# A change to a kernel

A Trainium2 kernel in raw Bass. Each change is traced through the code before it is run; then its result is given, and at the end why.

## The inputs

From the reference program:

~~~python
kernel_name = 'mk_sandwich_d1_jaxref_r8_60c4e7'
~~~

The reference program's inputs, by name, type and shape:

~~~text
L0_attn_x: float32 [2, 1024, 128]
L0_attn_Wq: float32 [128, 1024]
L0_attn_Wk: float32 [128, 1024]
L0_attn_Wv: float32 [128, 1024]
L0_attn_Wo: float32 [1024, 128]
L0_attn_bo: float32 [128]
L0_attn_rel_pos_bias: float32 [16, 128]
L0_ffn_Wfc_s: float32 [128, 512]
L0_ffn_bfc_s: float32 [512]
L0_ffn_Wproj_s: float32 [512, 128]
L0_ffn_bproj_s: float32 [128]
L0_ffn_Wr: float32 [128, 8]
L0_ffn_Wfc: float32 [8, 128, 512]
L0_ffn_bfc: float32 [8, 512]
L0_ffn_Wproj: float32 [8, 512, 128]
L0_ffn_bproj: float32 [8, 128]
~~~

## The kernel

This version passes the check below. Parts that the changes do not touch are left out, as marked.

~~~python
from contextlib import ExitStack
import concourse.bass as bass
from concourse import mybir
def transformer_block(
    nc: bass.Bass,
    x: bass.AP,
    Wq: bass.AP,
    Wk: bass.AP,
    Wv: bass.AP,
    Wo: bass.AP,
    bo: bass.AP,
    rel_pos_bias: bass.AP,
    Wfc_s: bass.AP,
    bfc_s: bass.AP,
    Wproj_s: bass.AP,
    bproj_s: bass.AP,
    Wr: bass.AP,
    Wfc: bass.AP,
    bfc: bass.AP,
    Wproj: bass.AP,
    bproj: bass.AP,
    out: bass.AP,
):
    f32 = mybir.dt.float32
    f32r = mybir.dt.float32r
    ALU = mybir.AluOpType
    ACT = mybir.ActivationFunctionType
    AX = mybir.AxisListType.X
    P = 128
    B, T, D = x.shape
    H, R = rel_pos_bias.shape
    HD = Wq.shape[1]
    DH = HD // H
    NB = B * T // P
    QB = T // P
    GELU_EARLY = 1
    HI_BY_ACT = 3
    S = B * QB
    CH = 4
    W = CH * P
    NC = QB // CH
    E = Wr.shape[1]
    NE = E + 1
    HID = Wfc_s.shape[1]
    HB = HID // P
    NCH = NB // CH
    EPS = 1e-5
    MASKED = 1e30
    SCALE = -1.0 / DH
    assert (P, D, R, DH, B, NC) == (128, 128, 128, 64, 2, 2)
    LAG_PE = 2
    LAG_ACT = 2
    LAG_DVE = 2
    GROUPS = [1 if i < CH else 2 for i in range(QB)]
    G_UNIT = sum(GROUPS)
    G_HEAD = B * G_UNIT
    def group_of(s, g):
        return (s // QB) * G_UNIT + sum(GROUPS[: s % QB]) + g
    PV_SLOT = {}
    WO_SLOT = {}
    PV0 = [7, 8, 9, 9]
    PV1 = [11, 11, 11, 11, 13, 13, 13, 13]
    WO = [11, 15]
    QK = [0, 1]
# ... lines 65 to 69 left out
    QK_SLOT = {QK[0]: (0, 1, 0), QK[1]: (0, 1, 1), QB + QK[0]: (1, 0, 0), QB + QK[1]: (1, 0, 1)}
    TAIL = max(WO_SLOT) + 1
    NORMS = ([(0, CH * c) for c in range(NCH)] + [(n, QB * b) for b in range(B) for n in (1, 2)]
             + [(3, CH * c) for c in range(NCH)])
    norms_to = lambda n, lo: NORMS.index((n, lo)) + 1
    SHARED_USE = sorted([(s, "qk", n, b, half) for s, (n, b, half) in QK_SLOT.items()]
                        + [(s % S, "wo", -(s // S), b, c) for s, (b, c) in WO_SLOT.items()])
    assert len({u[0] for u in SHARED_USE}) == len(SHARED_USE)
    N_TURN = H * 2 * P // W
    v_dram = nc.dram_tensor("v_scratch", (B * T, HD), f32, kind="Internal").ap()
    gate_dram = nc.dram_tensor("gate_scratch", (E, B * T), f32, kind="Internal").ap()
    bias_dram = nc.dram_tensor("bias_scratch", (H, 3 * P), f32, kind="Internal").ap()
    ctx = ExitStack()
    with ctx:
        def sb(name, shape, dt=f32):
            return ctx.enter_context(nc.sbuf_tensor(name, shape, dt))
        def pb(name, shape):
            return ctx.enter_context(nc.psum_tensor(name, shape, f32))
        def sem(name):
            return ctx.enter_context(nc.semaphore(name))
# ... lines 90 to 120 left out
        var_eps = sb("var_eps", [P, NB])
        std = sb("std", [P, NB])
        newton = sb("newton", [P, NB])
        rstd = sb("rstd", [P, NB])
        wv_hi = pT_hi[1][:, 0:2, :].rearrange("p a b -> p (a b)")
        wv_lo = pT_lo[1][:, 0:2, :].rearrange("p a b -> p (a b)")
# ... lines 127 to 158 left out
        def scores_at(i):
            return P if i == CH else 0
        def scores_of(i):
            return score_ps[:, i * W:(i + 1) * W] if i < CH else score_ps[:, (i % 2) * T + scores_at(i):(i % 2 + 1) * T]
        def scores_before(i):
            banks_of = lambda j: {j} if j < CH else {2 * (j % 2), 2 * (j % 2) + 1}
            return max(j for j in range(i - QB, i) if banks_of(j % QB) & banks_of(i)) + 1
# ... lines 166 to 194 left out
        v_evac_dve = sem("v_evac_dve")
        v_stored = [sem(f"v_stored{r}") for r in range(4)]
        zeros_ready = sem("zeros_ready")
        wqk_hi_done = sem("wqk_hi_done")
# ... lines 199 to 253 left out
        def _(sp):
# ... lines 255 to 265 left out
            def store_v(t):
                sp.wait_ge(v_evac_act, t + 1)
                sp.wait_ge(v_evac_dve, t + 1)
                sp.dma_start(v_dram[t * P:(t + 1) * P, :], probs[t % 4][:]).then_inc(v_stored[t % 4], 16)
            def load_v(h, b):
                src = bass.AP(v_dram.tensor, h * DH + b * T * HD, [[HD, P], [P * HD, QB], [1, DH]])
                sp.dma_start(v_raw[b][:], src).then_inc(v_loaded[b], 16)
            def place_qk(h, b):
                sp.wait_ge(qk_lo, h * (2 * B) + 2 * b + 2)
                for part in range(2):
                    sp.dma_start(q_hl[b][part * DH:(part + 1) * DH, :].bitcast(f32),
                                 k_hl[b][0:DH, part, :].bitcast(f32)).then_inc(q_copied[b], 16)
                sp.wait_ge(q_copied[b], h * 32 + 32)
                sp.dma_start(k_hl[b][0:DH, :, :].bitcast(f32), k_hl[b][DH:P, :, :].bitcast(f32))\
                  .then_inc(k_copied[b], 16)
            def head(h, last=False):
                if not (isinstance(h, int) and h == 0):
                    sp.wait_ge(v_ready, h * B)
                load_v(h, 1)
                place_qk(h, 1)
                if not last:
                    sp.wait_ge(v_ready, h * B + 1)
                    load_v(h + 1, 0)
                    place_qk(h + 1, 0)
# ... lines 290 to 292 left out
            for r in range(4):
                sp.wait_ge(v_stored[r], 16 * (NB // 4))
            load_v(0, 0)
            head(0)
# ... lines 297 to 299 left out
            def load_expert(i, wf, wp):
                sp.dma_start(wfc_raw[i][:], wf).then_inc(moe_w_loaded[i], 16)
                sp.dma_start(wproj_raw[i][:], wp).then_inc(moe_w_loaded[i], 16)
            load_expert(0, Wfc_s, Wproj_s.rearrange("(k p) n -> p k n", p=P))
            load_expert(1, Wfc[0, :, :], Wproj[0, :, :].rearrange("(k p) n -> p k n", p=P))
            def expert_src(e):
                return (bass.AP(Wfc.tensor, (e - 1) * (D * HID), [[HID, P], [1, HID]]),
                        bass.AP(Wproj.tensor, (e - 1) * (D * HID), [[D, P], [P * D, HB], [1, D]]))
            def reload(e, i):
                sp.wait_ge(wproj_ready, e - 1)
                load_expert(i, *expert_src(e))
            def load_gates(e, i):
                if not (isinstance(e, int) and e <= 2):
                    sp.wait_ge(gated_ready, (e - 1) * NCH)
                sp.dma_start(gate_rows[i], bass.AP(gate_dram.tensor, (e - 1) * (B * T), [[0, P], [1, B * T]]))\
                  .then_inc(gates_loaded[i], 16)
            reload(2, 0)
            sp.wait_ge(gate_T_ready, 1)
            for j in range(CH):
                sp.dma_start(bass.AP(gate_dram.tensor, j * P, [[B * T, E], [W, NCH], [1, P]]),
                             gate_T[j * E:(j + 1) * E, :, :]).then_inc(gates_stored, 16)
            sp.wait_ge(gates_stored, 16 * CH)
            load_gates(1, 1)
            load_gates(2, 0)
            with sp.Fori(3, NE - 1, 2) as e:
                for i in range(2):
                    reload(e + i, 1 - i)
                    load_gates(e + i, 1 - i)
            for c in range(NCH):
                sp.wait_ge(result_ready, c + 1)
                sp.dma_start(out_blocks[:, CH * c:CH * (c + 1), :],
                             normed[:, CH * c:CH * (c + 1), :]).then_inc(result_stored, 16)
            sp.wait_ge(result_stored, 16 * NCH)
        @block.gpsimd
        def _(pool):
            own = [0]
            def then_wait(ins):
                own[0] += 1
                ins.then_inc(pool_done, 1)
                pool.wait_ge(pool_done, own[0])
            then_wait(pool.memset(ident[:], 0.0))
            pool.affine_select(out=ident[:], in_=ident[:], compare_op=ALU.not_equal, fill=1.0, base=0,
                               pattern=[[-1, P]], channel_multiplier=1).then_inc(ident_ready, 1)
            then_wait(pool.memset(exchange[:], 0.0))
            pool.affine_select(out=exchange[:], in_=exchange[:], compare_op=ALU.not_equal, fill=1.0,
                               base=1 - P, pattern=[[1, P]], channel_multiplier=1).then_inc(ident_ready, 1)
            def split_wqk(h):
                pool.sem_inc(pool_passed, 1)
                pool.tensor_copy(wqk_hi, wqk[:, h, :]).then_inc(wqk_hi_done, 1)
                pool.wait_ge(wqk_hi_done, h + 1)
                pool.sem_inc(pool_passed, 1)
                pool.tensor_tensor(wqk_lo, wqk[:, h, :], wqk_hi, ALU.subtract).then_inc(wqk_ready, 1)
            def take_bias(h, b):
                pool.sem_inc(pool_passed, 1)
                pool.tensor_copy(bias_b[b][:], bias_all[:, h, :]).then_inc(bias_ready, 1)
            def zero_pads():
                for c in range(NC):
                    for part in (pT_hi, pT_lo):
                        zero = part[c][:, CH * c + CH - 1, (CH - 2) * P:(CH - 1) * P]
                        pool.tensor_scalar(zero, ident[:], 0.0, None, ALU.mult).then_inc(zeros_ready, 1)
            def split_v(h, b):
                n = h * B + b
                pool.wait_ge(v_loaded[b], h * 16 + 16)
                pool.sem_inc(pool_passed, 1)
                pool.tensor_copy(v_hl[b][:, :, 0:DH], v_raw[b][:]).then_inc(v_hi_done, 1)
                pool.wait_ge(v_hi_done, n + 1)
                pool.tensor_tensor(v_hl[b][:, :, DH:2 * DH], v_raw[b][:], v_hl[b][:, :, 0:DH],
                                   ALU.subtract).then_inc(v_ready, 1)
            def add_head(h, b, c):
                n = h * (B * NC) + b * NC + c
                pool.wait_ge(wo_scaled, n + 1)
                if not (isinstance(n, int) and n == 0):
                    pool.wait_ge(acc_added, n)
                blocks = slice(QB * b + CH * c, QB * b + CH * (c + 1))
                pool.tensor_tensor(acc[:, blocks, :], acc[:, blocks, :],
                                   head_out[c][:].rearrange("p (t d) -> p t d", d=D), ALU.add)\
                    .then_inc(acc_added, 1)
            def slot(h, s, carried, last):
                if carried and s + S in WO_SLOT:
                    add_head(h - 1, *WO_SLOT[s + S])
                if s in WO_SLOT:
                    add_head(h, *WO_SLOT[s])
                if s == 1:
                    if carried:
                        pool.wait_ge(min_ready, h * S)
                    take_bias(h, 1)
                if s == 5:
                    pool.wait_ge(qk_psum, h * (2 * B) + 2 * B)
                    if not last:
                        split_wqk(h + 1)
                    if carried:
                        pool.wait_ge(oT_psum, h * (B * NC))
                    split_v(h, 1)
                if s == QB and not last:
                    pool.wait_ge(min_ready, h * S + QB)
                    take_bias(h + 1, 0)
                if s == QB + 5 and not last:
                    pool.wait_ge(oT_psum, h * (B * NC) + NC)
                    split_v(h + 1, 0)
            pool.wait_ge(wqk_loaded, 32)
            pool.wait_ge(wqk_scaled, 1)
            split_wqk(0)
            pool.wait_ge(wv_hi_done, 1)
            pool.tensor_tensor(wv_lo, wv[:], wv_hi, ALU.subtract).then_inc(wv_split, 1)
            zero_pads()
            pool.dma_start(acc[:], bass.AP(bo.tensor, 0, [[0, P], [0, NB], [1, D]])).then_inc(acc_started, 16)
            pool.dma_start(wr[:], Wr).then_inc(small_loaded, 16)
            for first_row, biases in ((0, bfc_s.rearrange("(k p) -> k p", p=P)),
                                      (HB, bfc.rearrange("e (k p) -> (e k) p", p=P)),
                                      (NE * HB, bproj_s.rearrange("(a n) -> a n", a=1)),
                                      (NE * HB + 1, bproj)):
                pool.dma_start(layer_bias[first_row:first_row + biases.shape[0], :], biases)\
                    .then_inc(small_loaded, 16)
            pool.wait_ge(bias_turned, N_TURN)
            take_bias(0, 0)
            pool.wait_ge(acc_started, 16)
            split_v(0, 0)
            for s in range(S):
                slot(0, s, False, False)
            with pool.Fori(1, H - 1) as h:
                for s in range(S):
                    slot(h, s, True, False)
            for s in range(S):
                slot(H - 1, s, True, True)
            def split_wfc(e, i):
                pool.wait_ge(moe_w_loaded[i], (e - i) * 16 + 32)
                if not (isinstance(e, int) and e < 2):
                    pool.wait_ge(fc_psum, (e - 1) * (NCH * HB))
                pool.sem_inc(pool_passed, 1)
                pool.tensor_copy(wfc_hi[i], wfc_raw[i][:]).then_inc(wfc_hi_done, 1)
                pool.wait_ge(wfc_hi_done, e + 1)
                pool.tensor_tensor(wfc_lo[i], wfc_raw[i][:], wfc_hi[i], ALU.subtract).then_inc(wfc_ready, 1)
            def split_wproj(e, i):
                if not (isinstance(e, int) and e < 2):
                    pool.wait_ge(moe_psum, (e - 1) * NCH)
                pool.sem_inc(pool_passed, 1)
                pool.tensor_copy(wproj_hi[i], wproj_raw[i][:]).then_inc(wproj_hi_done, 1)
                pool.wait_ge(wproj_hi_done, e + 1)
                pool.tensor_tensor(wproj_lo[i], wproj_raw[i][:], wproj_hi[i], ALU.subtract).then_inc(wproj_ready, 1)
            def add_expert(e, c):
                pool.wait_ge(gated_ready, e * NCH + c + 1)
                if not (isinstance(e, int) and e == 1):
                    pool.wait_ge(moe_added, (e - 2) * NCH + c + 1)
                cols = slice(c * W, (c + 1) * W)
                pool.sem_inc(pool_passed, 1)
                pool.tensor_tensor(acc_T[:, cols], acc_T[:, cols], gated[c % 2][:], ALU.add).then_inc(moe_added, 1)
            def expert(e, i):
                split_wfc(e + 1, i)
                add_expert(e, 0)
                split_wproj(e + 1, i)
                for c in range(1, NCH):
                    add_expert(e, c)
            pool.wait_ge(small_loaded, 16 * 5)
            then_wait(pool.tensor_copy(wr_hi, wr[:]))
            pool.tensor_tensor(wr_lo, wr[:], wr_hi, ALU.subtract).then_inc(wr_ready, 1)
            for s in range(S, TAIL):
                if s in WO_SLOT:
                    if WO_SLOT[s] == (B - 1, NC - 1):
                        pool.wait_ge(oT_psum, H * B * NC - 1)
                        split_wfc(0, 0)
                    add_head(H - 1, *WO_SLOT[s])
            split_wproj(0, 0)
            split_wfc(1, 1)
            split_wproj(1, 1)
            expert(1, 0)
            with pool.Fori(2, NE - 2, 2) as e:
                expert(e, 1)
                expert(e + 1, 0)
            for c in range(NCH):
                add_expert(NE - 1, c)
        @block.scalar
        def _(act):
            act.dma_start(rel[:], rel_pos_bias).then_inc(rel_loaded, 16)
            act.dma_start(wqk[:, :, 0:DH], Wq.rearrange("p (h d) -> p h d", h=H)).then_inc(wqk_loaded, 16)
            act.dma_start(wqk[:, :, DH:2 * DH], Wk.rearrange("p (h d) -> p h d", h=H)).then_inc(wqk_loaded, 16)
            act.dma_start(wv[:], Wv).then_inc(wv_loaded, 16)
            def root(n, lo, hi):
                act.wait_ge(var_ready, norms_to(n, lo))
                act.activation(std[:, lo:hi], var_eps[:, lo:hi], ACT.Sqrt).then_inc(std_ready, 1)
            def nT_evac(n, c):
                act.wait_ge(nT_psum, n * NCH + c + 1)
                act.activation(nT_hi[:, c * W:(c + 1) * W], trans_ps[c % 2][:], ACT.Copy)\
                   .then_inc(nT_hi_ready, 1)
            def split_qk_hi(h, b, half):
                act.wait_ge(qk_psum, h * (2 * B) + 2 * b + half + 1)
                if not (isinstance(h, int) and h == 0):
                    act.wait_ge(scores_ready, h * S + QB * b + QB - S)
                act.activation(k_hl[b][:, 0, half * W:(half + 1) * W], shared_ps[:], ACT.Copy).then_inc(qk_hi, 1)
            root(0, CH * 0, CH * 1)
            root(0, CH * 1, CH * 2)
            act.wait_ge(wqk_loaded, 32)
            act.activation(wqk[:, :, 0:DH], wqk[:, :, 0:DH], ACT.Copy, scale=SCALE).then_inc(wqk_scaled, 1)
            root(0, CH * 2, CH * 3)
            root(0, CH * 3, CH * 4)
            act.wait_ge(wv_loaded, 16)
            act.activation(wv_hi, wv[:], ACT.Copy).then_inc(wv_hi_done, 1)
            nT_evac(0, 0)
            nT_evac(0, 1)
            split_qk_hi(0, 0, 0)
            nT_evac(0, 2)
            split_qk_hi(0, 0, 1)
            nT_evac(0, 3)
            bias_flat = bias_all[:].rearrange("p h c -> p (h c)")
            for t in range(NB):
                act.wait_ge(v_psum, 2 * t + 1)
                if t >= 4:
                    act.wait_ge(v_stored[t % 4], 16 * (t // 4))
                act.activation(probs[t % 4][:, 0:W], banks[(2 * t) % 4], ACT.Copy).then_inc(v_evac_act, 1)
                n = t - (NB - N_TURN)
                if n >= 0:
                    act.wait_ge(bias_turn_psum, n + 1)
                    act.activation(bias_flat[:, n * W:(n + 1) * W], trans_ps[n % 2][:], ACT.Copy)\
                       .then_inc(bias_turned, 1)
            for r in range(4):
                act.wait_ge(v_stored[r], 16 * (NB // 4))
            def exp(h, s):
                n = P * (s % QB + 1)
                act.wait_ge(min_ready, h * S + s + 1)
                act.activation(probs[s % 4][:, 0:n], scores_of(s % QB)[:, 0:n], ACT.Exp,
                               bias=row_min[:, s:s + 1], scale=-1.0,
                               accum_out=row_sum[:, s:s + 1]).then_inc(probs_ready, 1)
            def split_hi(h, s):
                b, i = divmod(s, QB)
                c, q = divmod(i, CH)
                u = h * (B * NC) + b * NC + c
                if q == 0 and not (isinstance(u, int) and u < NC):
                    act.wait_ge(oT_psum, u - (NC - 1))
                for g in range(GROUPS[i]):
                    k = group_of(s, g)
                    m = min(CH, i + 1 - CH * g)
                    act.wait_ge(pT_psum, h * G_HEAD + k + 1)
                    act.activation(pT_hi[c][:, CH * g:CH * g + m, q * P:(q + 1) * P],
                                   trans_ps[k % 2][:, 0:m * P].rearrange("p (m q) -> p m q", q=P),
                                   ACT.Copy).then_inc(pT_hi_ready, 1)
            def copy_oT(h, b, c, j0, j1):
                if j1 < CH * (c + 1):
                    return
                act.wait_ge(oT_psum, h * (B * NC) + b * NC + c + 1)
                act.activation(oT[c][:], out_ps[:], ACT.Copy).then_inc(oT_ready, 1)
            def slot(h, s, carried, last):
                if s >= LAG_ACT:
                    split_hi(h, s - LAG_ACT)
                elif carried:
                    split_hi(h - 1, s - LAG_ACT + S)
                exp(h, s)
                if s in PV_SLOT:
                    copy_oT(h, *PV_SLOT[s])
                if carried and s + S in PV_SLOT:
                    copy_oT(h - 1, *PV_SLOT[s + S])
                if s in QK_SLOT:
                    nxt, b, half = QK_SLOT[s]
                    if not (nxt and last):
                        split_qk_hi(h + nxt, b, half)
            for s in range(S):
                slot(0, s, False, False)
            with act.Fori(1, H - 1) as h:
                for s in range(S):
                    slot(h, s, True, False)
            for s in range(S):
                slot(H - 1, s, True, True)
            def normalise_moe_in(b):
                act.wait_ge(offset_ready, b + 1)
                for t in range(QB * b, QB * (b + 1)):
                    act.activation(normed[:, t, :], x_sb[:, t, :], ACT.Identity, bias=offset[:, t:t + 1],
                                   scale=rstd[:, t:t + 1]).then_inc(moe_in_ready, 1)
            for s in range(S, TAIL):
                if s - LAG_ACT < S:
                    split_hi(H - 1, s - LAG_ACT)
                if s in PV_SLOT:
                    if s == max(PV_SLOT):
                        root(1, 0, QB)
                    copy_oT(H - 1, *PV_SLOT[s])
            root(2, 0, QB)
            normalise_moe_in(0)
            for c in range(NC):
                nT_evac(1, c)
            root(1, QB, NB)
            def hidden_units(e, c):
                def high(k):
                    act.wait_ge(hidden_ready, e * (NCH * HB) + c * HB + k + 1)
                    if k == 0 and not (isinstance(e, int) and e == 0 and c < 2):
                        act.wait_ge(moe_psum, e * NCH + c - 1)
                    act.sem_inc(act_passed, 1)
                    act.activation(hidden_hi[c % 2][k], hidden[c % 2][k], ACT.Copy).then_inc(hidden_hi_act, 1)
                for k in range(HB):
                    act.wait_ge(fc_psum, e * (NCH * HB) + c * HB + k + 1)
                    if not (isinstance(e, int) and e == 0 and c < 2):
                        act.wait_ge(hidden_lo_ready, e * (NCH * HB) + (c - 2) * HB + k + 1)
                    act.sem_inc(act_passed, 1)
                    act.activation(hidden[c % 2][k], banks[k], ACT.Gelu_apprx_tanh,
                                   bias=layer_bias_T[:, bass.ds(e * HB + k, 1)]).then_inc(hidden_ready, 1)
                    if 0 < k <= HI_BY_ACT:
                        high(k - 1)
            act.wait_ge(layer_bias_psum, 1)
            act.activation(layer_bias_T[:], shared_ps[:, 0:NE * HB + NE], ACT.Copy).then_inc(layer_bias_ready, 1)
            act.wait_ge(layer_bias_ready, 1)
            if GELU_EARLY:
                hidden_units(0, 0)
            root(2, QB, NB)
            normalise_moe_in(1)
            if not GELU_EARLY:
                hidden_units(0, 0)
            hidden_units(0, 1)
            for c in range(NC, NCH):
                nT_evac(1, c)
            act.wait_ge(logit_ready, 1)
            act.activation(rank[:], logit[:], ACT.Exp).then_inc(exp_ready, 1)
            hidden_units(0, 2)
            hidden_units(0, 3)
            with act.Fori(1, NE) as e:
                for c in range(NCH):
                    hidden_units(e, c)
            for c in range(NCH):
                root(3, CH * c, CH * (c + 1))
        @block.vector
        def _(dve):
            own = [0]
            def then_wait(ins):
                own[0] += 1
                ins.then_inc(dve_done, 1)
                dve.wait_ge(dve_done, own[0])
            dve.memset(bias_line[:, 0:P], 0.0)
            then_wait(dve.memset(bias_line[:, 2 * P:3 * P], MASKED))
            dve.wait_ge(rel_loaded, 16)
            then_wait(dve.tensor_scalar(bias_line[:, P:2 * P], rel[:], rel[:, 0:1], SCALE,
                                        ALU.subtract, ALU.mult))
            def moments(src, lo, hi, first=0):
                for t in range(lo, hi):
                    last = dve.bn_stats(stats[:, t, :], src[:, t - first, :])
                then_wait(last)
                for t in range(lo, hi):
                    last = dve.bn_aggr(mv[:, t, :], stats[:, t, :])
                then_wait(last)
                dve.tensor_scalar(var_eps[:, lo:hi], mv[:, lo:hi, 1], EPS, None, ALU.add).then_inc(var_ready, 1)
            def inverse_std(n, lo, hi):
                r, v, t = rstd[:, lo:hi], var_eps[:, lo:hi], newton[:, lo:hi]
                dve.wait_ge(std_ready, norms_to(n, lo))
                then_wait(dve.reciprocal(r, std[:, lo:hi]))
                then_wait(dve.tensor_tensor(t, r, r, ALU.mult))
                then_wait(dve.scalar_tensor_tensor(out=t, in0=t, scalar=-0.5, in1=v, op0=ALU.mult, op1=ALU.mult))
                then_wait(dve.scalar_tensor_tensor(out=r, in0=t, scalar=1.5, in1=r, op0=ALU.add, op1=ALU.mult))
            def normalise(dst, src, lo, hi, first=0):
                for t in range(lo, hi):
                    last = dve.tensor_scalar(dst[:, t, :], src[:, t - first, :], mv[:, t, 0:1], rstd[:, t:t + 1],
                                             ALU.subtract, ALU.mult)
                return last
            def nT_evac(n, c):
                dve.wait_ge(nT_hi_ready, n * NCH + c + 1)
                dve.tensor_tensor(nT_lo[:, c * W:(c + 1) * W], trans_ps[c % 2][:],
                                  nT_hi[:, c * W:(c + 1) * W], ALU.subtract).then_inc(nT_ready, 1)
            def split_qk_lo(h, b, half):
                cols = slice(half * W, (half + 1) * W)
                dve.wait_ge(qk_hi, h * (2 * B) + 2 * b + half + 1)
                dve.tensor_tensor(k_hl[b][:, 1, cols], shared_ps[:], k_hl[b][:, 0, cols],
                                  ALU.subtract).then_inc(qk_lo, 1)
            for c in range(NCH):
                dve.wait_ge(x_loaded[c], 16)
                moments(x_sb, CH * c, CH * (c + 1))
            for c in range(NCH):
                inverse_std(0, CH * c, CH * (c + 1))
                normalise(normed, x_sb, CH * c, CH * (c + 1)).then_inc(normed_ready, 1)
                if c:
                    nT_evac(0, c - 1)
                if c >= 2:
                    split_qk_lo(0, 0, c - 2)
            nT_evac(0, NCH - 1)
            for t in range(NB):
                dve.wait_ge(v_psum, 2 * t + 2)
                if t >= 4:
                    dve.wait_ge(v_stored[t % 4], 16 * (t // 4))
                dve.tensor_copy(probs[t % 4][:, W:2 * W], banks[(2 * t + 1) % 4]).then_inc(v_evac_dve, 1)
            def row_minimum(h, s):
                b, i = divmod(s, QB)
                ps = scores_of(i)
                n, near = P * (i + 1), min(2 * P, P * (i + 1))
                dve.wait_ge(scores_ready, h * S + s + 1)
                if i == 0:
                    dve.wait_ge(bias_ready, h * B + b + 1)
                start = 3e38
                if i >= 2:
                    dve.tensor_reduce(far_min[:, s:s + 1], ps[:, 0:n - near], AX, ALU.min)\
                       .then_inc(far_ready, 1)
                    dve.wait_ge(far_ready, h * (B * (QB - 2)) + b * (QB - 2) + i - 1)
                    start = far_min[:, s:s + 1]
                dve.sem_inc(dve_passed, 1)
                dve.tensor_tensor_reduce(out=ps[:, n - near:n], in0=ps[:, n - near:n],
                                         in1=bias_b[b][:, 2 * P - near:2 * P], scale=1.0, scalar=start,
                                         op0=ALU.add, op1=ALU.min,
                                         accum_out=row_min[:, s:s + 1]).then_inc(min_ready, 1)
            def split_lo(h, s):
                b, i = divmod(s, QB)
                c, q = divmod(i, CH)
                for g in range(GROUPS[i]):
                    k = group_of(s, g)
                    m = min(CH, i + 1 - CH * g)
                    dst = (slice(None), slice(CH * g, CH * g + m), slice(q * P, (q + 1) * P))
                    dve.wait_ge(pT_hi_ready, h * G_HEAD + k + 1)
                    dve.tensor_tensor(pT_lo[c][dst], trans_ps[k % 2][:, 0:m * P].rearrange("p (m q) -> p m q", q=P),
                                      pT_hi[c][dst], ALU.subtract).then_inc(pT_ready, 1)
            def invert_sums(h, b, c, j0, j1):
                if j0 > 0:
                    return
                s = QB * b + CH * c
                dve.wait_ge(probs_ready, h * S + s + CH)
                dve.reciprocal(row_inv[:, s:s + CH], row_sum[:, s:s + CH]).then_inc(inv_ready, 1)
            def scale_head(h, b, c):
                n = h * (B * NC) + b * NC + c
                dve.wait_ge(wo_psum, n + 1)
                dve.wait_ge(inv_ready, n + 1)
                if not (isinstance(n, int) and n < NC):
                    dve.wait_ge(acc_added, n - (NC - 1))
                blocks = slice(QB * b + CH * c, QB * b + CH * (c + 1))
                dve.tensor_tensor(head_out[c][:].rearrange("p (t d) -> p t d", d=D),
                                  shared_ps[:].rearrange("p (t d) -> p t d", d=D),
                                  row_inv[:, blocks].unsqueeze(2).broadcast_to([P, CH, D]),
                                  ALU.mult).then_inc(wo_scaled, 1)
            def slot(h, s, carried, last):
                row_minimum(h, s)
                if s >= LAG_DVE:
                    split_lo(h, s - LAG_DVE)
                elif carried:
                    split_lo(h - 1, s - LAG_DVE + S)
                for slots, do in ((PV_SLOT, invert_sums), (WO_SLOT, scale_head)):
                    if s in slots:
                        do(h, *slots[s])
                    if carried and s + S in slots:
                        do(h - 1, *slots[s + S])
                if s in QK_SLOT:
                    nxt, b, half = QK_SLOT[s]
                    if not (nxt and last):
                        split_qk_lo(h + nxt, b, half)
            for s in range(S):
                slot(0, s, False, False)
            with dve.Fori(1, H - 1) as h:
                for s in range(S):
                    slot(h, s, True, False)
            for s in range(S):
                slot(H - 1, s, True, True)
            def add_normed(b):
                lo, hi = QB * b, QB * (b + 1)
                inverse_std(1, lo, hi)
                dve.tensor_tensor(shift[:, lo:hi], mv[:, lo:hi, 0], rstd[:, lo:hi], ALU.mult)
                for t in range(lo, hi):
                    last = dve.scalar_tensor_tensor(out=x_sb[:, t, :], in0=acc[:, t, :],
                                                    scalar=rstd[:, t:t + 1], in1=x_sb[:, t, :],
                                                    op0=ALU.mult, op1=ALU.add)
                then_wait(last)
                moments(x_sb, lo, hi)
            def moe_in_scale(b):
                lo, hi = QB * b, QB * (b + 1)
                inverse_std(2, lo, hi)
                dve.scalar_tensor_tensor(out=offset[:, lo:hi], in0=mv[:, lo:hi, 0], scalar=-1.0,
                                         in1=rstd[:, lo:hi], op0=ALU.mult, op1=ALU.mult).then_inc(offset_ready, 1)
            for s in range(S, TAIL):
                if s - LAG_DVE < S:
                    split_lo(H - 1, s - LAG_DVE)
                if s in PV_SLOT:
                    invert_sums(H - 1, *PV_SLOT[s])
                if s == S + LAG_DVE - 1:
                    dve.wait_ge(acc_added, (H - 1) * B * NC + NC)
                    moments(acc, 0, QB)
                if s in WO_SLOT:
                    if s == max(WO_SLOT):
                        add_normed(0)
                    scale_head(H - 1, *WO_SLOT[s])
            moe_in_scale(0)
            dve.wait_ge(acc_added, H * B * NC)
            moments(acc, QB, NB)
            for c in range(NC):
                nT_evac(1, c)
            add_normed(1)
            moe_in_scale(1)
            def split_hidden(e, c):
                for k in range(HB):
                    raw, hi, lo = (a[c % 2][k] for a in (hidden, hidden_hi, hidden_lo))
                    if k == 0 and not (isinstance(e, int) and e == 0 and c < 2):
                        dve.wait_ge(moe_psum, e * NCH + c - 1)
                    if k < HI_BY_ACT:
                        dve.wait_ge(hidden_hi_act, (e * NCH + c) * HI_BY_ACT + k + 1)
                    else:
                        dve.wait_ge(hidden_ready, e * (NCH * HB) + c * HB + k + 1)
                        dve.sem_inc(dve_passed, 1)
                        dve.tensor_copy(hi, raw).then_inc(hidden_hi_dve, 1)
                        dve.wait_ge(hidden_hi_dve, (e * NCH + c) * (HB - HI_BY_ACT) + k - HI_BY_ACT + 1)
                    dve.sem_inc(dve_passed, 1)
                    dve.tensor_tensor(lo, raw, hi, ALU.subtract).then_inc(hidden_lo_ready, 1)
            def gate_expert(e, c, i):
                cols = slice(c * W, (c + 1) * W)
                bias = layer_bias_T[:, bass.ds(NE * HB + e, 1)]
                dve.wait_ge(moe_psum, e * NCH + c + 1)
                if isinstance(e, int) and e == 0:
                    dve.tensor_scalar(acc_T[:, cols], trans_ps[c % 2][:], bias, None, ALU.add)\
                       .then_inc(gated_ready, 1)
                    return
                if c == 0:
                    dve.wait_ge(gates_loaded[i], (e + i) * 8)
                if not (isinstance(e, int) and e == 1 and c < 2):
                    dve.wait_ge(moe_added, (e - 1) * NCH + c - 1)
                dve.sem_inc(dve_passed, 1)
                dve.scalar_tensor_tensor(out=gated[c % 2][:], in0=trans_ps[c % 2][:], scalar=bias,
                                         in1=gate_rows[i][:, cols], op0=ALU.add, op1=ALU.mult)\
                   .then_inc(gated_ready, 1)
            dve.wait_ge(layer_bias_ready, 1)
            split_hidden(0, 0)
            for c in range(NC, NCH):
                nT_evac(1, c)
            split_hidden(0, 1)
            for k in range(E):
                last = dve.memset(order[:, k:k + 1], float(E - k))
            then_wait(last)
            dve.wait_ge(logit_psum, 1)
            parts = out_ps[:, 0:2 * NB * E].rearrange("p (t h e) -> p t h e", h=2, e=E)
            each = lambda a: a.unsqueeze(2).broadcast_to([P, NB, E])
            then_wait(dve.tensor_copy(logit[:], parts[:, :, 1, :]))
            then_wait(dve.tensor_tensor(logit[:], parts[:, :, 0, :], logit[:], ALU.add))
            then_wait(dve.tensor_reduce(top[0][:], logit[:], AX, ALU.max))
            dve.tensor_tensor(logit[:], logit[:], each(top[0][:]), ALU.subtract).then_inc(logit_ready, 1)
            dve.wait_ge(exp_ready, 1)
            prefer = order[:].unsqueeze(1).broadcast_to([P, NB, E])
            for i in range(2):
                then_wait(dve.tensor_reduce(top[i][:], rank[:], AX, ALU.max))
                then_wait(dve.tensor_tensor(pick[i][:], rank[:], each(top[i][:]), ALU.is_equal))
                then_wait(dve.tensor_tensor(pick[i][:], pick[i][:], prefer, ALU.mult))
                then_wait(dve.tensor_reduce(first[:], pick[i][:], AX, ALU.max))
                then_wait(dve.tensor_tensor(pick[i][:], pick[i][:], each(first[:]), ALU.is_equal))
                if i == 0:
                    then_wait(dve.scalar_tensor_tensor(
                        out=rank[:].rearrange("p t e -> p (t e)"), in0=pick[0][:].rearrange("p t e -> p (t e)"),
                        scalar=-2.0, in1=rank[:].rearrange("p t e -> p (t e)"), op0=ALU.mult, op1=ALU.add))
            then_wait(dve.tensor_tensor(first[:], top[0][:], top[1][:], ALU.add))
            then_wait(dve.reciprocal(first[:], first[:]))
            for i in range(2):
                then_wait(dve.tensor_tensor(top[i][:], top[i][:], first[:], ALU.mult))
                then_wait(dve.tensor_tensor(pick[i][:], pick[i][:], each(top[i][:]), ALU.mult))
            dve.tensor_tensor(gate[:], pick[0][:], pick[1][:], ALU.add).then_inc(gate_ready, 1)
            gate_expert(0, 0, 0)
            split_hidden(0, 2)
            gate_expert(0, 1, 0)
            dve.wait_ge(gate_T_psum, 1)
            dve.tensor_copy(gate_T, out_ps[0:CH * E, :].rearrange("p (c q) -> p c q", q=P))\
               .then_inc(gate_T_ready, 1)
            split_hidden(0, 3)
            gate_expert(0, 2, 0)
            for t in range(NB):
                dve.tensor_scalar(x_sb[:, t, :], x_sb[:, t, :], shift[:, t:t + 1], None, ALU.subtract)
            def expert(e, i, before):
                for c in range(NCH):
                    split_hidden(e, c)
                    if c:
                        gate_expert(e, c - 1, i)
                    else:
                        gate_expert(before, NCH - 1, 1 - i)
# ... lines 852 to 855 left out
            def out_moments(c):
                moe_out = (shared_ps, out_ps)[c % 2][:].rearrange("p (t d) -> p t d", d=D)
                blocks = slice(CH * c, CH * (c + 1))
                dve.wait_ge(moe_out_psum, c + 1)
                then_wait(dve.tensor_copy(normed[:, blocks, :], moe_out))
                moments(normed, CH * c, CH * (c + 1))
            def add_out(c):
                lo, hi = CH * c, CH * (c + 1)
                inverse_std(3, lo, hi)
                then_wait(normalise(normed, normed, lo, hi))
                dve.tensor_tensor(normed[:, lo:hi, :], normed[:, lo:hi, :], x_sb[:, lo:hi, :], ALU.add)\
                   .then_inc(result_ready, 1)
# ... lines 868 to 882 left out
        def _(pe):
            def three(dst, w_hi, w_lo, m_hi, m_lo, start=True, stop=True):
                pe.matmul(dst, w_hi, m_hi, start=start, stop=False)
                pe.matmul(dst, w_hi, m_lo, start=False, stop=False)
                return pe.matmul(dst, w_lo, m_hi, start=False, stop=stop)
            def transposes(n, c):
                if n:
                    pe.wait_ge(moe_in_ready, CH * (c + 1))
                else:
                    pe.wait_ge(normed_ready, c + 1)
                if n or c >= 2:
                    pe.wait_ge(nT_ready, n * NCH + c - 1)
                for j in range(CH):
                    last = pe.transpose(trans_ps[c % 2][:, j * P:(j + 1) * P], normed[:, CH * c + j, :], ident[:])
                last.then_inc(nT_psum, 1)
            def project_qk(h, b, half):
                pe.wait_ge(wqk_ready, h + 1)
                cols = slice(b * T + half * W, b * T + (half + 1) * W)
                three(shared_ps[:], wqk_hi, wqk_lo, nT_hi[:, cols], nT_lo[:, cols]).then_inc(qk_psum, 1)
            pe.wait_ge(ident_ready, 1)
# ... lines 903 to 911 left out
            for t in range(NB):
                if t % CH == 0:
                    pe.wait_ge(nT_ready, t // CH + 1)
                for half in range(2):
                    if t >= 2:
                        pe.wait_ge(v_evac_act if half == 0 else v_evac_dve, t - 1)
                    cols, rows = slice(half * W, (half + 1) * W), slice(t * P, (t + 1) * P)
                    three(banks[(2 * t + half) % 4], nT_hi[:, rows], nT_lo[:, rows],
                          wv_hi[:, cols], wv_lo[:, cols]).then_inc(v_psum, 1)
                n = t - (NB - N_TURN)
# ... lines 922 to 930 left out
            def wait_shared(h, s, last):
                uses = [u for u in SHARED_USE if u[0] < s and not (isinstance(h, int) and h == 0 and u[2] < 0)
                        and not (last and u[2] > 0)]
                if isinstance(h, int) and h == 0 and not uses:
                    pe.wait_ge(qk_lo, NC)
                    return
                _, kind, n, b, part = uses[-1] if uses else SHARED_USE[-1]
                n = h + n if uses else h - 1
                if kind == "qk":
                    pe.wait_ge(qk_lo, n * (2 * B) + 2 * b + part + 1)
                else:
                    pe.wait_ge(wo_scaled, n * (B * NC) + b * NC + part + 1)
            def scores(h, s):
                b, i = divmod(s, QB)
                if i == 0:
                    pe.wait_ge(k_copied[b], h * 16 + 16)
                if not (isinstance(h, int) and h == 0 and s < CH):
                    pe.wait_ge(probs_ready, h * S + s - i + scores_before(i))
                q = q_hl[b][:, i * P:(i + 1) * P]
# ... lines 950 to 957 left out
            def transpose_probs(h, s, g):
                i = s % QB
                k = group_of(s, g)
                if g == 0:
                    pe.wait_ge(probs_ready, h * S + s + 1)
                if not (isinstance(h, int) and h == 0 and k < 2):
                    pe.wait_ge(pT_ready, h * G_HEAD + k - 1)
                for j in range(CH * g, min(CH * (g + 1), i + 1)):
                    o = (j - CH * g) * P
                    last = pe.transpose(trans_ps[k % 2][:, o:o + P], probs[s % 4][:, j * P:(j + 1) * P], ident[:])
                last.then_inc(pT_psum, 1)
            def values(h, b, c, j0, j1):
                u = h * (B * NC) + b * NC + c
                nk = CH * (c + 1)
                if j0 == 0:
                    pe.wait_ge(pT_ready, h * G_HEAD + group_of(QB * b + CH * c + CH - 1, c) + 1)
                    if c == 0:
                        pe.wait_ge(v_ready, h * B + b + 1)
                    if isinstance(u, int) and u == 0:
                        pe.wait_ge(zeros_ready, 2 * NC)
                    else:
# ... lines 979 to 986 left out
            def project_out(h, b, c, j0, j1):
                if j0 == 0:
                    pe.wait_ge(oT_ready, h * (B * NC) + b * NC + c + 1)
                for j in range(j0, j1):
                    last = pe.matmul(shared_ps[:, j * P:(j + 1) * P], oT[c][:, j * P:(j + 1) * P],
                                     wo[:, h, :], start=True, stop=True)
                if j1 == CH:
                    last.then_inc(wo_psum, 1)
            def fillers(h, s, last):
                first = isinstance(h, int) and h == 0
                pieces = []
                for n, at in ((h - 1, s + S), (h, s)):
# ... lines 999 to 1007 left out
                if s in QK_SLOT:
                    nxt, b, half = QK_SLOT[s]
                    if not (nxt and last):
                        pieces.append(lambda: (wait_shared(h, s, last), project_qk(h + nxt, b, half)))
                return pieces
            def slot(h, s, carried, last):
                scores(h, s)
                pieces = fillers(h, s, last)
                n, t = (h, s - LAG_PE) if s >= LAG_PE else (h - 1, s - LAG_PE + S)
                if s >= LAG_PE or carried:
                    for g in range(GROUPS[t % QB]):
                        transpose_probs(n, t, g)
                        if pieces:
                            pieces.pop(0)()
                for piece in pieces:
                    piece()
# ... lines 1024 to 1043 left out
            def logits():
                pe.wait_ge(wr_ready, 1)
                pe.wait_ge(nT_ready, 2 * NCH)
                for t in range(NB):
                    for part in (nT_hi, nT_lo):
                        last = pe.matmul(out_ps[:, 2 * E * t:2 * E * t + 4 * DH], part[:, t * P:(t + 1) * P],
                                         wqk_hl[:], start=part is nT_hi, stop=part is nT_lo)
                last.then_inc(logit_psum, 1)
            def hidden_units(e, c, i):
                for k in range(HB):
                    if not (isinstance(e, int) and e == 0 and c == 0):
                        pe.wait_ge(hidden_ready, e * (NCH * HB) + (c - 1) * HB + k + 1)
                    ws, ts = slice(k * P, (k + 1) * P), slice(c * W, (c + 1) * W)
                    three(banks[k], wfc_hi[i][:, ws], wfc_lo[i][:, ws], nT_hi[:, ts], nT_lo[:, ts])\
                        .then_inc(fc_psum, 1)
            def second_layer(e, c, i):
                pe.wait_ge(hidden_lo_ready, e * (NCH * HB) + c * HB + HB)
                if c == 0:
                    pe.wait_ge(wproj_ready, e + 1)
                if not (isinstance(e, int) and e == 0 and c < 2):
                    pe.wait_ge(gated_ready, e * NCH + c - 1)
                for k in range(HB):
                    last = three(trans_ps[c % 2][:], wproj_hi[i][:, k, :], wproj_lo[i][:, k, :],
                                 hidden_hi[c % 2][k], hidden_lo[c % 2][k], start=k == 0, stop=k == HB - 1)
                last.then_inc(moe_psum, 1)
            def expert(e, i, before):
                pe.wait_ge(wfc_ready, e + 1)
                for c in range(NCH):
                    hidden_units(e, c, i)
                    if c:
                        second_layer(e, c - 1, i)
                    else:
                        second_layer(before, NCH - 1, 1 - i)
            def transpose_gates():
                pe.wait_ge(gate_ready, 1)
                for c in range(NCH):
                    last = pe.transpose(out_ps[0:CH * E, c * P:(c + 1) * P],
                                        gate[:, CH * c:CH * (c + 1), :].rearrange("p j e -> p (j e)"), ident[:])
                last.then_inc(gate_T_psum, 1)
# ... lines 1083 to 1105 left out
            def transpose_out(c):
                pe.wait_ge(moe_added, (NE - 2) * NCH + c + 1)
                if c >= 2:
                    pe.wait_ge(var_ready, norms_to(3, CH * (c - 2)))
                for j in range(CH):
                    t = CH * c + j
                    last = pe.transpose((shared_ps, out_ps)[c % 2][:, j * P:(j + 1) * P],
                                        acc_T[:, t * P:(t + 1) * P], ident[:])
                last.then_inc(moe_out_psum, 1)
# ... lines 1115 to 1127 left out
_INS = ["L0_attn_x", "L0_attn_Wq", "L0_attn_Wk", "L0_attn_Wv", "L0_attn_Wo", "L0_attn_bo",
        "L0_attn_rel_pos_bias", "L0_ffn_Wfc_s", "L0_ffn_bfc_s", "L0_ffn_Wproj_s", "L0_ffn_bproj_s",
        "L0_ffn_Wr", "L0_ffn_Wfc", "L0_ffn_bfc", "L0_ffn_Wproj", "L0_ffn_bproj"]
def kernel(**inputs):
# ... lines 1132 to 1137 left out
    for name in _INS:
        a = _np.ascontiguousarray(inputs[name])
        arrays[f"in_{name}"] = a
        args.append(nc.dram_tensor(f"in_{name}", a.shape, _mybir.dt.from_np(a.dtype), kind="ExternalInput").ap())
    shape = inputs["L0_attn_x"].shape
    args.append(nc.dram_tensor("out_0", shape, _mybir.dt.float32, kind="ExternalOutput").ap())
# ... lines 1144 to 1147 left out
~~~

## The check

Each version is built for the chip and then run in the instruction-level simulator with its race detector on. The run must end, and the outputs must be finite and agree with the reference within bounds. A version can fail by a data race, a semaphore race, a deadlock, NaN or inf, wrong values, a read of memory that it has not written, or a refusal by the build. The simulator fills memory that was never written with NaN and refuses most reads of bytes that still belong to an earlier tile.

## Change 1, to the kernel above

~~~diff
--- before.py
+++ after.py
@@ -485,20 +485,21 @@
                 if not (isinstance(h, int) and h == 0):
                     act.wait_ge(scores_ready, h * S + QB * b + QB - S)
                 act.activation(k_hl[b][:, 0, half * W:(half + 1) * W], shared_ps[:], ACT.Copy).then_inc(qk_hi, 1)
-            root(0, CH * 0, CH * 1)
-            root(0, CH * 1, CH * 2)
+            root(0, 0, CH)
+            root(0, CH, 2 * CH)
+            nT_evac(0, 0)
             act.wait_ge(wqk_loaded, 32)
             act.activation(wqk[:, :, 0:DH], wqk[:, :, 0:DH], ACT.Copy, scale=SCALE).then_inc(wqk_scaled, 1)
-            root(0, CH * 2, CH * 3)
-            root(0, CH * 3, CH * 4)
+            root(0, 2 * CH, 3 * CH)
+            nT_evac(0, 1)
             act.wait_ge(wv_loaded, 16)
             act.activation(wv_hi, wv[:], ACT.Copy).then_inc(wv_hi_done, 1)
-            nT_evac(0, 0)
-            nT_evac(0, 1)
+            root(0, 3 * CH, 4 * CH)
             split_qk_hi(0, 0, 0)
             nT_evac(0, 2)
             split_qk_hi(0, 0, 1)
             nT_evac(0, 3)
+            act.activation(std[:], rstd[:], ACT.Exp)
             bias_flat = bias_all[:].rearrange("p h c -> p (h c)")
             for t in range(NB):
                 act.wait_ge(v_psum, 2 * t + 1)
@@ -510,10 +511,10 @@
                     act.wait_ge(bias_turn_psum, n + 1)
                     act.activation(bias_flat[:, n * W:(n + 1) * W], trans_ps[n % 2][:], ACT.Copy)\
                        .then_inc(bias_turned, 1)
-            for r in range(4):
-                act.wait_ge(v_stored[r], 16 * (NB // 4))
             def exp(h, s):
                 n = P * (s % QB + 1)
+                if isinstance(h, int) and h == 0 and s < 4:
+                    act.wait_ge(v_stored[s], 16 * (NB // 4))
                 act.wait_ge(min_ready, h * S + s + 1)
                 act.activation(probs[s % 4][:, 0:n], scores_of(s % QB)[:, 0:n], ACT.Exp,
                                bias=row_min[:, s:s + 1], scale=-1.0,
@@ -655,7 +656,6 @@
             for c in range(NCH):
                 dve.wait_ge(x_loaded[c], 16)
                 moments(x_sb, CH * c, CH * (c + 1))
-            for c in range(NCH):
                 inverse_std(0, CH * c, CH * (c + 1))
                 normalise(normed, x_sb, CH * c, CH * (c + 1)).then_inc(normed_ready, 1)
                 if c:
~~~

### Trace

1. The hunks, in the diff's order.
   - ACT prologue: the four `root(0, ...)` calls keep their ranges under new spellings. `nT_evac(0, 0)` moves ahead of the `wqk` scaling and `nT_evac(0, 1)` ahead of the `wv` copy. The fourth root now follows `wv_hi`. Touched: `std`, `var_eps`, `trans_ps`, `nT_hi`, `var_ready`, `std_ready`, `nT_psum`, `nT_hi_ready`.
   - ACT: new `act.activation(std[:], rstd[:], ACT.Exp)`, with no increment.
   - ACT: the loop waiting on all four `v_stored[r]` before the heads goes. `exp` gains a wait on `v_stored[s]` for h = 0, s < 4.
   - DVE: the second `for c in range(NCH)` header goes, so moments, `inverse_std`, `normalise`, `nT_evac` and `split_qk_lo` share one loop.

2. Constants. `NC == 2` and `CH = 4` give QB = 8. With B = 2, NB = 16 and NCH = 4. `NORMS` begins (0,0), (0,4), (0,8), (0,12), so `norms_to` gives 1, 2, 3, 4 for the four roots. The spellings `2 * CH` and `3 * CH` are 8 and 12, the same keys as before, so the lookup is unchanged.

3. Removed `v_stored` waits. Each store of tile t reads `probs[t % 4]` and adds 16 to `v_stored[t % 4]`, so four stores per buffer end at 64 = `16 * (NB // 4)`. Does any `exp` write a buffer still being stored? For h = 0, `exp` s = 0..3 waits for `v_stored[s] >= 64` before it writes `probs[s]`. For s = 4 the buffer is `probs[0]`, already covered by the s = 0 wait on the same queue. Other users of `probs` are PE transposes, which wait on `probs_ready`. All Fori heads come later. The full count of a DMA's semaphore means the data has landed, as the Trainium skill's page DMA: Bandwidth & Descriptors states. This place closes on the new wait inside `exp`.

4. The new Exp. It reads all 16 columns of `rstd` and writes all 16 of `std`. Who orders it after the DVE work? It follows `nT_evac(0, 3)`, which waits `nT_psum >= 4`. The fourth transpose group waits `normed_ready >= 4`, incremented by the last `normalise`, after `then_wait` covered both the reciprocal reading `std` and the write of `rstd`. Both operands are SBUF fp32. `std` is next read in `inverse_std(1, ...)`, which waits for the later `root(1, ...)` on ACT to rewrite those columns. ACT is a strict FIFO, and `std_ready` from that root follows the Exp. The values are exponentials of inverse deviations and are never consumed. No fault appears here, provided the queues reach this line.

5. The merged DVE loop, trip c = 0. `moments` raises `var_ready` to 1. `inverse_std(0, 0, 4)` waits `std_ready >= 1`. ACT's first instruction, `root(0, 0, CH)`, waits `var_ready >= 1` and supplies it. `normalise` raises `normed_ready` to 1.

6. Trip c = 1. `moments` raises `var_ready` to 2; ACT's second root raises `std_ready` to 2; `normed_ready` becomes 2. Then `nT_evac(0, 0)` waits `nT_hi_ready >= 1`. ACT's `nT_evac(0, 0)` comes right after its second root and waits `nT_psum >= 1`, from a PE transpose that needs only `normed_ready >= 1` and the identity. The PE prologue order is partly left out (lines 903 to 911), but this trip needs nothing from DVE beyond what it has produced. `nT_ready` becomes 1.

7. Trip c = 2, first part. `moments` raises `var_ready` to 3. ACT meanwhile passes the DMA wait for `wqk` and scales it, then `root(0, 8, 12)` waits `var_ready >= 3` and raises `std_ready` to 3. DVE normalises and `normed_ready` is 3. DVE `nT_evac(0, 1)` waits `nT_hi_ready >= 2`; ACT's `nT_evac(0, 1)` is next in its queue and waits `nT_psum >= 2`, which is available. `nT_ready` becomes 2.

8. Trip c = 2, last part. `if c >= 2: split_qk_lo(0, 0, c - 2)` still sits inside the loop, so DVE issues `split_qk_lo(0, 0, 0)` with `dve.wait_ge(qk_hi, 1)`. Where does `qk_hi` become 1? The only increment is in ACT's `split_qk_hi`, first called as `split_qk_hi(0, 0, 0)`. In the new ACT order the queue before it reads: `nT_evac(0, 1)`, the wait for `wv_loaded`, the `wv_hi` copy, `root(0, 3 * CH, 4 * CH)`, then `split_qk_hi(0, 0, 0)`.

9. The fourth root runs `act.wait_ge(var_ready, norms_to(0, 12))`, that is `var_ready >= 4`. Could `var_ready` hold 4 already? Its only increment is the last line of `moments`, and DVE has called that three times, for c = 0, 1, 2. The fourth call is `moments(x_sb, 12, 16)` in trip c = 3, behind the `qk_hi` wait. Previously all four `moments` calls ran in their own loop, so `var_ready` was 4 before any `split_qk_lo`. Now DVE holds `qk_hi >= 1` and ACT holds `var_ready >= 4`, each in front of the other's increment.

10. Can another engine break the cycle? SP, Pool and PE only wait on or increment other semaphores here: no printed line of theirs increments `qk_hi` or `var_ready`. Left-out PE lines could delay `nT_psum` or `qk_psum`, and ACT does not even reach its wait on `qk_psum`. DMA timing does not matter either, since `x_loaded[3]` arriving early does not move DVE past its own queue's wait.

11. Trip c = 3 would need `std_ready >= 4`, from the same fourth root, and is never reached. The Exp and the first head lie later still.

12. Weighing. Steps 3 and 4 close with named waits. The cycle of steps 8 and 9 holds on every schedule and is met in the prologue, before any output is produced. The forecast is that ACT stays at `var_ready >= 4` with the value 3 and DVE at `qk_hi >= 1` with the value 0, and the run stops without ending.

Verdict before the run: it deadlocks (chance of passing: 2 in 100).

### Result

The version deadlocked.

~~~text
DeadlockException: Deadlock detected!
simulate(): machine quiescent with 28 timeline(s) still parked — deadlock:
  core 0 I-1571: parked on SemWait { wait: SyncWait { sync_type: semaphore, id: 146, ant_name: Some("qk_hi"), wait_mode: sem_ge_imm, wait_value: Some(1), wait_reg: None }, receive_overhead_ns: 7 }
  core 0 I-288: parked on SemWait { wait: SyncWait { sync_type: semaphore, id: 115, ant_name: Some("bias_turned"), wait_mode: sem_ge_imm, wait_value: Some(8), wait_reg: None }, receive_overhead_ns: 8 }
  core 0 I-3171: parked on SemWait { wait: SyncWait { sync_type: semaphore, id: 124, ant_name: Some("normed_ready"), wait_mode: sem_ge_imm, wait_value: Some(4), wait_reg: None }, receive_overhead_ns: 12 }
[cut]
~~~

## Trying a fix

Steps 8 and 9 found it: `I-1571` parks on `qk_hi` at 1, and PE's likely line `I-3171` parks on `normed_ready` at 4, which trip c = 3 raises. A repair must put `split_qk_hi(0, 0, 0)` ahead of the fourth root, keeping the merged loop.

~~~diff
--- before.py
+++ after.py
@@ -495,6 +495,6 @@
             act.wait_ge(wv_loaded, 16)
             act.activation(wv_hi, wv[:], ACT.Copy).then_inc(wv_hi_done, 1)
+            split_qk_hi(0, 0, 0)
             root(0, 3 * CH, 4 * CH)
-            split_qk_hi(0, 0, 0)
             nT_evac(0, 2)
             split_qk_hi(0, 0, 1)
~~~

`qk_hi` reaches 1 before ACT waits on `var_ready` at 4, so DVE enters trip c = 3 and meets the root there. The risk is the hidden PE order, but the original DVE loop also waited on `qk_hi` at 1 before its fourth `normed_ready`, so `project_qk(0, 0, 0)` cannot need that count. Root order and all counts stay. The new Exp and the moved `v_stored` waits have not yet run and carry the remaining doubt. Chance of passing: 90 in 100.

The patched version passed the check.

The run confirms that the new ACT order breaks the cycle: ACT's split no longer sits behind `var_ready` 4. It was not run on a chip. The patch cures the fault and keeps the hunks, and chunk 3's `moments` still follow the first Q/K split on DVE, as the merged loop orders them. "A repair must put" is too strong: DVE's split after its fourth `moments` breaks the cycle too. The Exp and the `v_stored` hunk were not tested alone.

## Why change 1 failed

The rule, from the code and message, is that a wait in an in-order queue cannot be met by an increment queued behind it, directly or through another engine. Before the change the fourth root already stood ahead of `split_qk_hi(0, 0, 0)` on ACT. What protected it was DVE's separate first loop, which made all four `moments` calls before any `split_qk_lo`. The Trainium skill's PSUM page calls the ScalarE and VectorE queues strict FIFO, so a chip would hang too (not run).

The trace in hindsight. The trace's forecast was right, and steps 8 and 9 decided it. The printed part of the message shows the park on `qk_hi` but not ACT's on `var_ready`, which rests on the code.

Step 3 is false in "Other users of `probs` are PE transposes": the V evacuations on ACT and DVE write it and SP's `store_v` reads it. Its verdict stands, since each store waits for both evacuations.

Step 5 is false in calling `root(0, 0, CH)` ACT's first instruction: four `act.dma_start` calls precede it. No semaphore wait stands before it, so the step's conclusion holds.

Steps 6 and 7 leaned on the partly left-out PE prologue; the park on `qk_hi` agrees with DVE having reached trip 2. The patched version still has the moved `v_stored` waits and the added Exp, so the simulator accepts both together with the rest; that settles nothing about the chip.

To carry over. When two loops on one engine are merged, list the increments of the first loop's later trips that now fall behind the second body's waits, and check the other engines' queues for a wait on one of them, directly or through a further engine, before the increment that would release the loop.
